# Graph attention layer followed by sliced token attention over nodes

A Trainium2 kernel in raw Bass, and a series of changes to it. Each change is traced through the code, then its result is given.

The kernel normalises node tiles on DVE, turns and projects them on PE, and stores the projected rows in the DRAM `table`. In the main loop Pool gathers the rows of each edge group into one of `NB` = 4 slots, ACT forms exponentials and scales part of the rows, PE sums them with one-hot matmuls into `SUMS`, and DVE merges the sums into `acc`. Tiles whose edges are complete pass through the activation, a second normalisation and the slice softmax inside the same loop, and their token sums gather in `TOK`. After the loop come the remaining tiles, the attention between tokens and the final product that is added to `xs`. PSUM is held as eight full banks under several names, and counting semaphores order the five engines; `keep_busy` issues dummy matmuls whose result is not used.

## The inputs

The reference program's inputs, by name, type and shape:

~~~text
x: float32 [3125, 256]
src: int32 [53125]
dst: int32 [53125]
L0_gnn_W: float32 [256, 256]
L0_gnn_att_src: float32 [4, 64]
L0_gnn_att_dst: float32 [4, 64]
L0_gnn_bias: float32 [256]
L0_ffn_W_fx: float32 [256, 512]
L0_ffn_b_fx: float32 [512]
L0_ffn_W_x: float32 [256, 512]
L0_ffn_b_x: float32 [512]
L0_ffn_W_slice: float32 [64, 64]
L0_ffn_b_slice: float32 [64]
L0_ffn_W_q: float32 [64, 64]
L0_ffn_W_k: float32 [64, 64]
L0_ffn_W_v: float32 [64, 64]
L0_ffn_W_out: float32 [512, 256]
L0_ffn_b_out: float32 [256]
L0_ffn_temperature: float32 [1, 8, 1, 1]
~~~

## The kernel

This version passes the check below. Parts that the changes do not touch are left out, as marked.

~~~python
from contextlib import ExitStack
import concourse.bass as bass
from concourse import mybir
F32 = mybir.dt.float32
BF16 = mybir.dt.bfloat16
I32 = mybir.dt.int32
ALU = mybir.AluOpType
ACT = mybir.ActivationFunctionType
X = mybir.AxisListType.X
XY = mybir.AxisListType.XY
P = 128
ROW = 512
CPG = 8
GE = CPG * P
SPREAD = 60.0
EPS = 1e-5
class Own:
    def __init__(self, eng, sem, base):
        self.eng, self.sem, self.base, self.k = eng, sem, base, 0
    def add(self, ins):
        ins.then_inc(self.sem, 1)
        self.k += 1
    def wait(self):
        self.eng.wait_ge(self.sem, self.base + self.k)
class Chain:
    def __init__(self, eng, sem):
        self.eng, self.sem, self.base, self.k = eng, sem, 0, 0
    def add(self, ins):
        ins.then_inc(self.sem, 1)
        self.k += 1
        return ins
    def wait(self):
        self.eng.wait_ge(self.sem, self.base + self.k)
def build(nc, x, src, dst, W, att_src, att_dst, gbias, W_fx, b_fx, W_x, b_x, W_slice, b_slice,
          W_q, W_k, W_v, W_out, b_out, temperature, out):
    N, D = x.shape
    E = src.shape[0]
    H, C = att_src.shape
    FH = temperature.shape[1]
    G = W_slice.shape[1]
    HG = FH * G
    NT = -(-N // P)
    LAST = N - (NT - 1) * P
    NG = -(-E // GE)
    NG += NG % 2
    ROWS = NG * GE // ROW
    FULL = E // ROW
    REST = E - FULL * ROW
    TW = D + H
    AW = D + 2 * H
    RPG = GE // ROW
    NB = 4
    PAD_BASE = (ROWS // 32) * 32 if ROWS % 32 else ROWS - 32
    assert D == 256 and H * C == D and HG == 512 and G == 64 and NT % 2 == 1 and NG % NB == 0 and ROWS <= P
    assert FULL >= PAD_BASE and LAST < P
    table = nc.dram_tensor("table", [NT * P, TW], F32, kind="Internal").ap()
    slots_d = nc.dram_tensor("slots_d", [ROWS, ROW], BF16, kind="Internal").ap()
    ctx = ExitStack()
    with ctx:
        def sb(name, shape, dt=F32):
            return ctx.enter_context(nc.sbuf_tensor(name, shape, dt))
        def sem(name):
            return ctx.enter_context(nc.semaphore(name))
        bank = [ctx.enter_context(nc.psum_tensor(f"bank{i}", [P, 512], F32)) for i in range(8)]
# ... lines 65 to 155 left out
        ACH = 3
        NCH = ROWS * 4
        dst_d = nc.dram_tensor("dst_d", [NCH, P], F32, kind="Internal").ap()
        BIG = 1e30
# ... lines 160 to 215 left out
        TOK = [bank[j // 2][:, (j % 2) * D:(j % 2 + 1) * D] for j in range(4)]
        SUMS, LOOK, WP, LOGIT, ELU, TR = (bank[i] for i in (2, 3, 4, 5, 6, 7))
        TL = 2
        NI = NG // NB
        TPI = NB // 2
        IN_LOOP = TPI * (NI - TL)
        assert NT - IN_LOOP == 3 and IN_LOOP % 2 == 0
        XB = 6
        XL = -(-(NT - 1) // XB) + 1
        EDGE_AT = 2 * (NT // 4)
        wself = bank[7][:, 0:NT * H].rearrange("p (t h) -> p t h", h=H)
        first_of = [i * XB for i in range(XL - 1)] + [NT - 1, NT]
        def tiles_of(i):
            return slice(first_of[i], first_of[i + 1])
        def flat(a):
            return a.rearrange("p a b -> p (a b)")
        VWO = (4, 5, 3, 7)
        def logits_of(t):
            return LOGIT if t % 2 == 0 else SUMS
        def runs(t):
            return not isinstance(t, int) or t >= 0
        def by_head(a):
            return a.rearrange("p (h g) -> p h g", g=G)
        def over_slices(a):
            return a.unsqueeze(2).broadcast_to((a.shape[0], FH, G))
        def abs3(blk):
            return ab3[:, bass.ds(blk, 1), :, :].rearrange("p t e c -> p (t e c)")
        block = ctx.enter_context(nc.Block())
        @block.sync
        def _(sp):
# ... lines 246 to 249 left out
            sp.wait_ge(s_pool, 1)
            sp.dma_start(xs[0:LAST, NT - 1, :], x[(NT - 1) * P:N, :]).then_inc(s_x[XL - 1], 16)
            sp.dma_start(Wx[:, :, :], W_x.rearrange("(k p) n -> p k n", p=P)).then_inc(s_w2, 16)
            sp.dma_start(Ws2[0:G, :], W_slice).then_inc(s_w2, 16)
            sp.dma_start(Ws2[G:P, :], W_slice).then_inc(s_w2, 16)
            sp.dma_start(bxT[:, :], b_x.rearrange("(h c) -> c h", c=G), allow_slow_non_contiguous=True).then_inc(s_w2, 16)
            sp.dma_start(bsl[:, :], b_slice.rearrange("(a n) -> a n", a=1)).then_inc(s_w2, 16)
            sp.dma_start(tmp8[:, :], temperature.rearrange("a h b c -> (a b c) h").broadcast_to((P, FH))).then_inc(s_w2, 16)
# ... lines 258 to 262 left out
            def put(t):
                sp.wait_ge(s_xpc, t + 1)
                sp.dma_start(table[bass.ds(t * P, P), :], acc[:, bass.ds(t, 1), 0:TW]).then_inc(s_tab, 16)
            with sp.Fori(0, EDGE_AT) as t:
                put(t)
# ... lines 268 to 271 left out
            def spread_slots(g, b):
                if not isinstance(g, int) or g >= 2:
                    sp.wait_ge(s_ot, g - 1)
                sp.dma_start(db[:, b, :], slots_d.rearrange("(g r) c -> g (r c)", r=RPG)[bass.ds(g, 1), :]
                             .broadcast_to((P, GE))).then_inc(s_db[b], 16)
# ... lines 277 to 285 left out
            with sp.Else():
                sp.dma_start(dst_d.rearrange("(r i) c -> r (i c)", i=4), edf[:, :]).then_inc(x_dst, 16)
                sp.wait_ge(x_dst, 16)
                with sp.Fori(0, 2 * NT) as n:
                    with sp.Fori(0, NCH) as k:
                        sp.wait_ge(x_go, n * NCH + k + 1)
                        sp.dma_start(xdst, dst_d[bass.ds(k, 1), :].broadcast_to((P, P))).then_inc(x_db, 16)
            def store(t, b, n):
                sp.wait_ge(s_yo, t + 1)
                sp.dma_start(out[bass.ds(t * P, n), :], y[0:n, b, :]).then_inc(s_st[b], 16)
            with sp.Fori(0, NT // 2) as i:
                for u in range(2):
# ... lines 298 to 302 left out
        def _(pool):
# ... lines 304 to 310 left out
            pool.affine_select(out=ident[:, :], in_=ident[:, :], compare_op=ALU.not_equal, fill=1.0, base=0,
                               pattern=[[-1, P]], channel_multiplier=1).then_inc(s_const, 1)
            pool.tensor_copy(lane[:, :], lane_i[:, :]).then_inc(s_const, 1)
            pool.tensor_copy(cols[:, :], cols_i[:, :]).then_inc(s_const, 1)
            pool.memset(ones[:, :], 1.0).then_inc(s_const, 1)
            pool.memset(onesb[:, :], 1.0).then_inc(s_const, 1)
            pool.memset(acc[:, NT, :], 0.0).then_inc(s_const, 1)
            pool.memset(ab3[:, NT, :, :], 0.0).then_inc(s_const, 1)
            pool.memset(blb[:, :], 0.0).then_inc(s_const, 1)
            pool.wait_ge(s_tab, 16 * NT)
            def gather(g, b):
                if not isinstance(g, int) or g >= NB:
                    pool.wait_ge(s_mm, g - NB + 1)
                pool.wait_ge(s_ix, g + 1)
                pool.sem_inc(s_turn, 1)
                for c in range(CPG):
                    pool.indirect_dma_start(
                        gt[:, b, c, :], None, table,
                        bass.IndirectOffsetOnAxis(idxg[:, b, c:c + 1], 0)).then_inc(s_gat[b], 16)
            pool.wait_ge(s_flag, 1)
            general = pool.value_load(flag[0:1, 0:1], min_val=0, max_val=1)
            with pool.If(general == 0):
                for g in range(NB):
                    gather(g, g)
                with pool.Fori(1, NG // NB) as i:
                    for u in range(NB):
                        gather(NB * i + u, u)
            with pool.Else():
                with pool.Fori(0, 2 * NT) as n:
                    with pool.Fori(0, NG) as m:
                        for u in range(CPG):
                            pool.wait_ge(x_ix, n * NCH + CPG * m + u + 1)
                            pool.sem_inc(x_turn, 1)
                            pool.indirect_dma_start(xrow, None, table, bass.IndirectOffsetOnAxis(idxg[:, 0, 0:1], 0)).then_inc(x_gat[u], 16)
                            pool.wait_ge(x_gat[u], 16 * (n * NG + m + 1))
                            pool.sem_inc(x_got, 1)
        @block.scalar
        def _(act):
# ... lines 349 to 358 left out
            def deviation(i):
                act.wait_ge(s_var, i + 1)
                act.activation(rstd[:, tiles_of(i)], mv[:, tiles_of(i), 1], ACT.Sqrt).then_inc(s_sd, 1)
            def evac_xT(t, b):
                act.wait_ge(s_xnT, t + 1)
                act.copy(xT[:, b, :], pT[b][:, 0:D]).then_inc(s_xTc, 1)
            def take(t, b):
                act.wait_ge(s_xp, t + 1)
                act.copy(flat(acc[:, bass.ds(t, 1), :]), bank[5 + b][:, 0:AW]).then_inc(s_xpc, 1)
            deviation(0)
            evac_xT(0, 0)
# ... lines 370 to 377 left out
            act.wait_ge(s_idx, 1)
            act.copy(idxg[:, :, :].rearrange("p b c -> p (b c)"), idx[:, 0:NB * CPG]).then_inc(s_ix, NB)
            act.wait_ge(s_ea, 1)
            act.activation(ab[:, :, :], uv[:, :, :], ACT.Exp).then_inc(s_ex, 1)
            act.activation(wself, su[:, :, :], ACT.Exp).then_inc(s_ex, 1)
            for k in range(2):
                act.wait_ge(s_wxT, k + 1)
                act.copy(WxT[:, :, k * P:(k + 1) * P], bank[k][:, :].rearrange("p (j n) -> p j n", j=4)).then_inc(s_wxTc, 1)
            def half_a(t):
                act.wait_ge(s_rd, t + 1)
                for h in range(H):
                    last = act.activation(ELU[:, h * C:(h + 1) * C], flat(acc[:, bass.ds(t, 1), h * C:(h + 1) * C]), ACT.Copy, scale=rden[:, h:h + 1])
                last.then_inc(s_zz, 1)
            def elu(t):
                act.wait_ge(s_z, t + 1)
                act.activation(zr[:, :], z[:, :], ACT.Relu, scale=-1.0).then_inc(s_r, 1)
                act.wait_ge(s_r, t + 1)
                act.activation(ELU[:, 0:D], zr[:, :], ACT.Exp, scale=-1.0).then_inc(s_e, 1)
            def root(t, n):
                act.wait_ge(s_var2, t + 1)
                act.activation(sdf[:, 0:n], mvf[:, 0:n, 1], ACT.Sqrt).then_inc(s_sd2, 1)
            def turn(t):
                act.wait_ge(s_n2T, t + 1)
                act.copy(xTf[:, :], TR[:, 0:D]).then_inc(s_n2c, 1)
            def exps(t, LOGIT=LOGIT):
                act.wait_ge(s_nm, t + 1)
                for h in range(FH):
                    s = slice(h * G, (h + 1) * G)
                    last = act.activation(LOGIT[:, s], LOGIT[:, s], ACT.Exp, bias=mx[:, h:h + 1], accum_out=sm[:, h:h + 1])
                last.then_inc(s_exl, 1)
            def close(t, n=P, TR=TR):
                act.wait_ge(s_swT, t + 1)
                for j in range(4):
                    last = act.activation(swT[:, j, bass.ds(t * P, n)], TR[:, j * P:j * P + n], ACT.Copy,
                                          accum_out=flat(nrt[:, bass.ds(t, 1), j:j + 1]))
                last.then_inc(s_swc, 1)
            def pick(g, u):
                act.copy(idxg[:, u, :], idx[:, bass.ds(g * CPG, CPG)]).then_inc(s_ix, 1)
            def rates(i, u):
                g, b = NB * i + u, u % 2
                if not (isinstance(i, int) and g < 2):
                    act.wait_ge(s_we, g - 1)
                act.wait_ge(s_gat[u], 16 * CPG * (i + 1))
                act.activation(ee[:, b, :, 0:H], gt[:, u, :, D:D + H], ACT.Exp, bias=nG[:, 0:1])
                act.activation(ee[:, b, :, H:2 * H], gt[:, u, :, D:D + H], ACT.Exp, bias=nG[:, 1:2], scale=0.2).then_inc(s_ee, 1)
            def scale(i, u):
                g = NB * i + u
                act.wait_ge(s_wg, g + 1)
                for c in range(CPG - ACH, CPG):
                    for h in range(H):
                        r = gt[:, u, c, h * C:(h + 1) * C]
                        last = act.activation(r, r, ACT.Copy, scale=gt[:, u, c, D + h:D + h + 1])
                last.then_inc(s_sca, 1)
            def iteration(i):
                for u in range(NB):
                    t = TPI * (i - TL) + u // 2
                    rates(i, u)
                    if not isinstance(i, int) or i < NI - 1:
                        pick(NB * (i + 1) + u, u)
                    if u % 2 == 0:
                        if runs(t):
                            half_a(t)
                        scale(i, u)
                        if runs(t - 3):
                            close(t - 3)
                        if runs(t):
                            elu(t)
                    else:
                        if runs(t - 2):
                            turn(t - 2)
                        scale(i, u)
                        if runs(t - 2):
                            exps(t - 2)
                        if u == NB - 1 and runs(t):
                            root(t, 2)
            act.wait_ge(s_flag, 1)
            general = act.value_load(flag[0:1, 0:1], min_val=0, max_val=1)
            with act.If(general == 0):
                for i in range(TL + 2):
                    iteration(i)
                with act.Fori(TL + 2, NI - 1) as i:
                    iteration(i)
                iteration(NI - 1)
                t = IN_LOOP
                half_a(t)
                turn(t - 2)
                elu(t)
                close(t - 3, TR=LOOK)
# ... lines 466 to 484 left out
            with act.Else():
                def pick1(q, k):
                    act.wait_ge(x_go, q + 1)
                    act.copy(idxg[:, 0, 0:1], idx_of(k)).then_inc(x_ix, 1)
                with act.Fori(0, NT) as j:
                    with act.Fori(0, NCH) as k:
# ... lines 491 to 497 left out
                def tiles(t, n, rows=P):
                    for k in range(n):
                        half_a(t + k)
                        elu(t + k)
                    root(t + n - 1, n)
                    for k in range(n):
                        turn(t + k)
                        exps(t + k)
                        close(t + k, rows)
                tiles(0, 2)
                with act.Fori(1, NT // 2) as i:
                    tiles(2 * i, 2)
                tiles(NT - 1, 1, LAST)
            act.wait_ge(s_fp, 1)
            act.copy(tokT[:, 0, :], bank[4][:, :]).then_inc(s_fa, 1)
            act.wait_ge(s_fp, 3)
            act.copy(nrow, bank[7][0:1, :]).then_inc(s_fa, 1)
            act.wait_ge(s_fp, 4)
            act.copy(stT[:, 0:HG // 2], bank[0][0:G, 0:HG // 2]).then_inc(s_fa, 1)
            act.wait_ge(s_fp, 6)
            act.copy(qkv[:, 0, :], bank[1][0:G, :]).then_inc(s_fa, 1)
            act.wait_ge(s_fp, 8)
            act.copy(qkv[:, 2, :], bank[6][0:G, :]).then_inc(s_fa, 1)
            for i in range(4):
                act.wait_ge(s_fp, 10 + i)
                act.copy(vwo[:, 2 * i:2 * i + 2, :], bank[VWO[i]][0:G, :].rearrange("p (h n) -> p h n", h=2)).then_inc(s_fa, 1)
                if i == 0:
                    act.wait_ge(s_fd, 4)
                    act.activation(at_e[:, :], at_s[:, :], ACT.Exp, scale=float(G) ** -0.5).then_inc(s_fa, 1)
            act.wait_ge(s_fd, 6)
            act.wait_ge(s_fp, 17)
            for j in range(2, 4):
                last = act.activation(Z[:, j, :], bank[0][:, (j % 2) * D:(j % 2 + 1) * D], ACT.Copy, scale=rz[:, j:j + 1])
            last.then_inc(s_fa, 1)
            def ffn2(t, b, n=P):
                if not isinstance(t, int) or t >= 2:
                    act.wait_ge(s_y, t - 1)
                act.copy(swb[:, b, :, 0:n], swT[:, :, bass.ds(t * P, n)]).then_inc(s_cp, 1)
            for t in range(2):
                ffn2(t, t)
            with act.Fori(1, NT // 2) as i:
                for u in range(2):
                    ffn2(2 * i + u, u)
            ffn2(NT - 1, 0, LAST)
        @block.tensor
        def _(pe):
            mm_ = nc.tensor.matmul
            def turn(t, b):
                pe.wait_ge(s_xn, t + 1)
                if not isinstance(t, int) or t >= 2:
                    pe.wait_ge(s_xTc, t - 1)
                for k in range(2):
                    last = nc.tensor.transpose(pT[b][:, k * P:(k + 1) * P], xn[:, b, k * P:(k + 1) * P], ident[:, :])
                last.then_inc(s_xnT, 1)
            def proj(t, b):
                pe.wait_ge(s_xTc, t + 1)
                if not isinstance(t, int) or t >= 2:
                    pe.wait_ge(s_xpc, t - 1)
                for k in range(2):
                    last = mm_(bank[5 + b][:, 0:AW], xT[:, b, k * P:(k + 1) * P], Wg[:, k, :], start=(k == 0), stop=(k == 1))
                last.then_inc(s_xp, 1)
            pe.wait_ge(s_const, 4)
            turn(0, 0)
            turn(1, 1)
            pe.wait_ge(s_watt, 2)
            proj(0, 0)
            turn(2, 0)
            proj(1, 1)
            with pe.Fori(1, EDGE_AT // 2) as i:
                for u in range(2):
                    turn(2 * i + u + 1, 1 - u)
                    proj(2 * i + u, u)
            pe.wait_ge(s_ef, 5)
            for i in range(4):
# ... lines 572 to 582 left out
            pe.wait_ge(s_gm, 1)
            mm_(bank[3][:, 0:NG], ones[0:1, :], gmf[:, :], start=True, stop=True).then_inc(s_gmT, 1)
            pe.wait_ge(s_r2, 1)
            nc.tensor.transpose(bank[5][0:2, 0:P], r2[:, :], ident[:, :]).then_inc(s_r2T, 1)
            pe.wait_ge(s_dg, 1)
            mm_(bank[6][:, 0:2], ones[0:2, :], dg2[:, :], start=True, stop=True).then_inc(s_G, 1)
            pe.wait_ge(s_edge, 1)
            pe.wait_ge(s_w2, 16 * 12)
# ... lines 591 to 605 left out
            def lookup(i, u):
                g, b = NB * i + u, u % 2
                pe.wait_ge(s_ot, g + 1)
                pe.wait_ge(s_ts, g + 1)
                if not (isinstance(i, int) and g == 0):
                    pe.wait_ge(s_ab, g)
                for c in range(CPG):
                    last = mm_(LOOK[:, c * 24:(c + 1) * 24], ot[:, b, c * P:(c + 1) * P], tsl[:, b, :], start=True, stop=True)
                last.then_inc(s_lk, 1)
            def sums(i, u):
                g, b = NB * i + u, u % 2
                pe.wait_ge(s_oh, g + 1)
                pe.wait_ge(s_sc, g + 1)
                pe.wait_ge(s_sca, g + 1)
                if not (isinstance(i, int) and g == 0):
                    pe.wait_ge(s_mg, g)
                for c in range(CPG):
                    last = mm_(SUMS[:, 0:D + H], oh[:, b, c, :], gt[:, u, c, 0:D + H], start=(c == 0), stop=(c == CPG - 1))
                last.then_inc(s_mm, 1)
            def keep_busy(n, bank=WP):
                for _ in range(n):
                    mm_(bank[:, :], onesb[:, :], blb[:, :], start=True, stop=True)
            def half_b(t, b, LOGIT=LOGIT, own_bank=False):
                pe.wait_ge(s_n2, t + 1)
                if not own_bank and not (isinstance(t, int) and t == 0):
                    pe.wait_ge(s_swc, t)
                for k in range(2):
                    last = nc.tensor.transpose(TR[:, k * P:(k + 1) * P], xn[:, b, k * P:(k + 1) * P], ident[:, :])
                last.then_inc(s_n2T, 1)
                mm_(LOGIT[:, :], onesb[:, :], blb[:, :], start=True, stop=False)
                pe.wait_ge(s_n2c, t + 1)
                for k in range(2):
                    last = mm_(LOGIT[:, :], xTf[:, k * P:(k + 1) * P], Wl[:, k, :], start=False, stop=(k == 1))
                last.then_inc(s_lg, 1)
            def close(t, b, n=P, TR=TR):
                pe.wait_ge(s_sw, t + 1)
                if TR is LOOK:
                    pe.wait_ge(s_swc, t)
                for j in range(4):
                    last = nc.tensor.transpose(TR[:, j * P:(j + 1) * P], sw[:, j * P:(j + 1) * P], ident[:, :])
                last.then_inc(s_swT, 1)
                for j in range(4):
                    last = mm_(TOK[j], sw[0:n, j * P:(j + 1) * P], xn[0:n, b, :], start=(isinstance(t, int) and t == 0 and j % 2 == 0),
                               stop=(isinstance(t, int) and t == NT - 1), skip_group_check=True)
                last.then_inc(s_tok, 1)
            def iteration(i):
                for u in range(NB):
                    if not (isinstance(i, int) and i == NI - 1 and u == NB - 1):
                        lookup(i + (u + 1) // NB, (u + 1) % NB)
                    t = TPI * (i - TL) + u // 2
                    if u % 2 == 0 and runs(t - 3):
                        close(t - 3, (u // 2 + 1) % 2)
                    if u % 2 == 1 and runs(t - 2):
                        half_b(t - 2, u // 2)
                    sums(i, u)
            pe.wait_ge(s_flag, 1)
            general = pe.value_load(flag[0:1, 0:1], min_val=0, max_val=1)
            with pe.If(general == 0):
                lookup(0, 0)
                for i in range(TL + 2):
                    iteration(i)
                with pe.Fori(TL + 2, NI - 1) as i:
                    iteration(i)
                iteration(NI - 1)
                pe.wait_ge(s_ab, NG)
                close(IN_LOOP - 3, 1, TR=LOOK)
                half_b(IN_LOOP - 2, 0, logits_of(IN_LOOP - 2), True)
                pe.wait_ge(s_mg, NG)
                half_b(IN_LOOP - 1, 1, logits_of(IN_LOOP - 1), True)
                keep_busy(2)
                close(IN_LOOP - 2, 0, TR=LOOK)
                keep_busy(10)
                close(IN_LOOP - 1, 1, TR=LOOK)
                keep_busy(4)
                half_b(IN_LOOP, 0, logits_of(IN_LOOP), True)
                for t in range(IN_LOOP, NT):
                    if t + 1 < NT:
                        half_b(t + 1, (t + 1) % 2, logits_of(t + 1), True)
                    keep_busy(2)
                    close(t, t % 2, P if t < NT - 1 else LAST, TR=LOOK)
            with pe.Else():
                with pe.Fori(0, NT) as j:
                    with pe.Fori(0, NCH) as k:
                        pe.wait_ge(x_diag, NCH * j + k + 1)
                        mm_(bank[0][:, 0:H * P], ones[:, :], xdiag, start=True, stop=True).then_inc(x_bc, 1)
                    pe.wait_ge(x_self, j + 1)
                    pe.sem_inc(x_turn_p, 1)
                    with pe.Fori(0, NCH) as k:
# ... lines 694 to 696 left out
                        pe.wait_ge(x_rows, NCH * j + k + 1)
                        mm_(bank[3][:, 0:D + H], xhotT, xrow[:, 0:D + H], start=True, stop=True).then_inc(x_sum, 1)
                def tile(t, b, n=P):
                    half_b(t, b)
                    close(t, b, n)
                for t in range(2):
                    tile(t, t)
                with pe.Fori(1, NT // 2) as i:
                    for u in range(2):
                        tile(2 * i + u, u)
                tile(NT - 1, 0, LAST)
            keep_busy(6)
            pe.wait_ge(s_f, 1)
            pe.wait_ge(s_swc, NT)
            for k in range(2):
                for j in range(4):
                    last = nc.tensor.transpose(bank[4 + k][:, j * P:(j + 1) * P], tokn[:, j, k * P:(k + 1) * P], ident[:, :])
                last.then_inc(s_fp, 1)
            for j in range(4):
                last = nc.tensor.transpose(bank[7][0:1, j * P:(j + 1) * P], tokn[:, j, D:D + 1], ident[:, :])
            last.then_inc(s_fp, 1)
            pe.wait_ge(s_fa, 2)
            pe.wait_ge(s_fd, 1)
            for h in range(FH):
                s = slice(h * G, (h + 1) * G)
                o = slice((h % 4) * G, (h % 4 + 1) * G)
                for k in range(2):
                    mm_(bank[3 * (h // 4)][0:G, o], Wf[:, k, s], tokT[:, k, s], start=(k == 0), stop=False)
                last = mm_(bank[3 * (h // 4)][0:G, o], bf[:, s], nrow[:, s], start=False, stop=True)
                if h % 4 == 3:
                    last.then_inc(s_fp, 1)
            pe.wait_ge(s_fa, 3)
            pe.wait_ge(s_fd, 2)
            for i, k in enumerate((1, 2, 6)):
                mm_(bank[k][0:G, :], Wq[:, i, :], stT, start=True, stop=True).then_inc(s_fp, 1)
            pe.wait_ge(s_fa, 4)
            pe.wait_ge(s_fd, 3)
            for h in range(FH):
                s = slice(h * G, (h + 1) * G)
                last = mm_(bank[0][0:G, s], qkv[:, 0, s], qkv[:, 1, s], start=True, stop=True)
            last.then_inc(s_fp, 1)
            pe.wait_ge(s_fa, 5)
            for h in range(FH):
                last = mm_(bank[VWO[h // 2]][0:G, (h % 2) * D:(h % 2 + 1) * D], qkv[:, 2, h * G:(h + 1) * G], Wo[:, h, :], start=True, stop=True)
                if h % 2 == 1:
                    last.then_inc(s_fp, 1)
            pe.wait_ge(s_fa, 7)
            for h in range(FH):
                s = slice(h * G, (h + 1) * G)
                last = nc.tensor.transpose(bank[1][0:G, s], at_e[:, s], ident[0:G, 0:G])
            last.then_inc(s_fp, 1)
            pe.wait_ge(s_fd, 5)
            for h in range(FH):
                o, j = G * (h % 2), h // 2
                last = mm_(bank[2][o:o + G, j:j + 1], at_T[:, h * G:(h + 1) * G], ones[0:G, 0:1], start=True, stop=True)
            last.then_inc(s_fp, 1)
            pe.wait_ge(s_fa, 10)
            for h in range(FH):
                o, j = G * (h % 2), h // 2
                last = mm_(bank[6 - 6 * (j // 2)][o:o + G, (j % 2) * D:(j % 2 + 1) * D], at_T[:, h * G:(h + 1) * G], vwo[:, h, :],
                           start=True, stop=True)
                if h % 4 == 3:
                    last.then_inc(s_fp, 1)
            def ffn2(t, b, n=P):
                pe.wait_ge(s_cp, t + 1)
                if not isinstance(t, int) or t >= 2:
                    pe.wait_ge(s_yo, t - 1)
                for j in range(4):
                    last = mm_(bank[b][0:n, 0:D], swb[:, b, j, 0:n], Z[:, j, :], start=(j == 0), stop=(j == 3))
                last.then_inc(s_y, 1)
            pe.wait_ge(s_fd, 7)
            pe.wait_ge(s_fa, 11)
            for t in range(2):
                ffn2(t, t)
            with pe.Fori(1, NT // 2) as i:
                for u in range(2):
                    ffn2(2 * i + u, u)
            ffn2(NT - 1, 0, LAST)
        @block.vector
        def _(v):
            own = Chain(v, s_dv)
            v.memset(ed[PAD_BASE:ROWS, :], N).then_inc(s_pad, 1)
            v.memset(es[PAD_BASE:ROWS, :], 0).then_inc(s_pad, 1)
            def attention_weights():
                v.wait_ge(s_w, 16 * 3)
                for i in range(2):
                    for k in range(2):
                        own.add(v.tensor_tensor(watt[:, k, :], Wg[:, k, 0:D], attb[:, i, :], ALU.mult))
                    own.wait()
                    v.tensor_reduce(Wg[:, :, D + i * H:D + (i + 1) * H],
                                    watt[:, :, :].rearrange("p k (h c) -> p k h c", c=C), X, ALU.add).then_inc(s_watt, 1)
                    v.wait_ge(s_watt, i + 1)
            def moments(i):
                tiles = range(NT)[tiles_of(i)]
                v.wait_ge(s_x[i], 16)
                for t in tiles:
                    own.add(v.bn_stats(st[:, t, :], xs[:, t, :]))
                own.wait()
                for t in tiles:
                    own.add(v.bn_aggr(mv[:, t, :], st[:, t, :]))
                own.wait()
                v.tensor_scalar(mv[:, tiles_of(i), 1], mv[:, tiles_of(i), 1], EPS, None, ALU.add).then_inc(s_var, 1)
            def inverse(i):
                v.wait_ge(s_sd, i + 1)
                own.add(v.reciprocal(rstd[:, tiles_of(i)], rstd[:, tiles_of(i)]))
                own.wait()
            def norm(t, b):
                if t >= 2:
                    v.wait_ge(s_xnT, t - 1)
                v.tensor_scalar(xn[:, b, 0:D], xs[:, t, :], mv[:, t, 0:1], rstd[:, t:t + 1], ALU.subtract, ALU.mult).then_inc(s_xn, 1)
            def edge_rows():
                v.wait_ge(s_ed, 32)
                own.add(v.tensor_scalar(emi[:, :], ed[:, :], P - 1, None, ALU.bitwise_and))
                own.add(v.tensor_copy(edf[:, :], ed[:, :]))
                v.wait_ge(s_es, 32)
                v.tensor_copy(esf[:, :], es[:, :]).then_inc(s_ef, 1)
                own.wait()
                v.tensor_copy(emf[:, :], emi[:, :]).then_inc(s_ef, 1)
                v.tensor_copy(emb[:, :], emi[:, :]).then_inc(s_ef, 1)
                v.tensor_reduce(mm[:, 0:1], edf[:, :], X, ALU.min).then_inc(s_ef, 1)
                v.tensor_reduce(mm[:, 1:2], edf[:, :], X, ALU.max).then_inc(s_ef, 1)
            def edge_chunks():
                v.wait_ge(s_const, 8)
                v.wait_ge(s_thr, 1)
                own.add(v.tensor_copy(thr[:, :], thr_i[:, :]))
# ... lines 822 to 857 left out
            own.add(v.tensor_reduce(r2[:, 0:1], a_src, XY, ALU.max))
            v.tensor_reduce(r2[:, 1:2], a_src, XY, ALU.min, negate=True).then_inc(s_r2, 1)
            own.wait()
            own.add(v.tensor_tensor(su[:, :, :], a_src, a_dst, ALU.add))
# ... lines 862 to 864 left out
            own.wait()
            v.tensor_scalar(dg2[:, :], ident[0:2, 0:2], g2[:, :], None, ALU.mult).then_inc(s_dg, 1)
            v.wait_ge(s_G, 1)
            own.add(v.tensor_copy(Gb[:, :], bank[6][:, 0:2]))
# ... lines 869 to 923 left out
            def a1(t):
                v.reciprocal(rden[:, :], flat(acc[:, bass.ds(t, 1), D:D + H])).then_inc(s_rd, 1)
            def a2(t):
                v.wait_ge(s_zz, t + 1)
                v.tensor_tensor(z[:, :], ELU[:, 0:D], gb[:, :], ALU.add).then_inc(s_z, 1)
# ... lines 929 to 946 left out
            def b0(p, n):
                v.wait_ge(s_sd2, p + 1)
                v.reciprocal(sdf[:, 0:n], sdf[:, 0:n]).then_inc(s_rs, 1)
                v.wait_ge(s_rs, p + 1)
            def b1(t, b, k):
                if not isinstance(t, int) or t >= 2:
                    v.wait_ge(s_tok, t - 1)
                v.tensor_scalar(xn[:, b, :], flat(xs[:, bass.ds(t, 1), :]), mvf[:, k, 0:1], sdf[:, k:k + 1],
                                ALU.subtract, ALU.mult).then_inc(s_n2, 1)
            def b2(t, LOGIT=LOGIT):
                v.wait_ge(s_lg, t + 1)
                v.tensor_reduce(mx[:, :], by_head(LOGIT[:, :]), X, ALU.max, negate=True).then_inc(s_nm, 1)
            def b3(t, LOGIT=LOGIT):
                o = Own(v, s_ownB, t)
                v.wait_ge(s_exl, t + 1)
                o.add(v.reciprocal(sm[:, :], sm[:, :]))
                o.wait()
                if not (isinstance(t, int) and t == 0):
                    v.wait_ge(s_tok, t)
                v.tensor_tensor(by_head(sw[:, :]), by_head(LOGIT[:, :]), over_slices(sm[:, :]), ALU.mult).then_inc(s_sw, 1)
            def quick():
                mine = Chain(v, s_quick)
# ... lines 969 to 986 left out
                def hot(i, u):
# ... lines 988 to 992 left out
                    if not first:
                        v.wait_ge(s_lk, g - 1)
                    v.tensor_scalar(tsa[:, b, :], abs3(blk), mhi[:, bass.ds(g, 1)], None, ALU.mult).then_inc(s_ta, 1)
                    v.tensor_scalar(ot[:, b, :], db[:, b, :], lane[:, :], None, ALU.is_equal).then_inc(s_ot, 1)
                    v.wait_ge(s_ta, g + 1)
                    v.scalar_tensor_tensor(tsl[:, b, :], abs3(blk + 1), mlo[:, bass.ds(g, 1)], tsa[:, b, :],
                                           ALU.mult, ALU.add).then_inc(s_ts, 1)
                def hot2(i, u):
                    g, b = NB * i + u, u % 2
                    if not (isinstance(i, int) and g < 2):
                        v.wait_ge(s_mm, g - 1)
                    v.tensor_tensor(oh[:, b, :, :], cols[:, :].unsqueeze(1).broadcast_to((P, CPG, P)),
                                    slot[:, bass.ds(g * CPG, CPG)].unsqueeze(2).broadcast_to((P, CPG, P)), ALU.is_equal).then_inc(s_oh, 1)
                def weigh(i, u, t=None):
                    g, b = NB * i + u, u % 2
                    v.wait_ge(s_lk, g + 1)
                    v.tensor_reduce(abe[:, b, :, :], LOOK[:, 0:CPG * 24].rearrange("p (c e k) -> p c e k", c=CPG, k=3), X, ALU.add).then_inc(s_ab, 1)
                    v.wait_ge(s_ee, g + 1)
                    v.wait_ge(s_ab, g + 1)
                    v.tensor_tensor(we[:, b, :, :], abe[:, b, :, :], ee[:, b, :, :], ALU.mult).then_inc(s_we, 1)
                    v.wait_ge(s_we, g + 1)
                    wp = WP[:, b * 32:b * 32 + CPG * H].rearrange("p (c h) -> p c h", h=H)
# ... lines 1015 to 1024 left out
                def merge(i, u, blk=None):
                    g, b = NB * i + u, u % 2
                    if blk is None:
                        blk = v.value_load(gblk[0:1, bass.ds(g, 1)], min_val=0, max_val=NT - 1)
                    v.wait_ge(s_mm, g + 1)
                    if not (isinstance(i, int) and g == 0):
                        v.wait_ge(s_mg, g)
                    for m, k in ((mhi, 0), (mlo, 1)):
                        a = flat(acc[:, bass.ds(blk + k, 1), 0:D + H])
                        last = v.scalar_tensor_tensor(a, SUMS[:, 0:D + H], m[:, bass.ds(g, 1)], a, ALU.mult, ALU.add)
                    last.then_inc(s_mg, 1)
                def iteration(i):
                    for u in range(NB):
                        more = not (isinstance(i, int) and i == NI - 1 and u == NB - 1)
                        t = TPI * (i - TL) + u // 2
                        k = u // 2
                        if u % 2 == 0 and runs(t):
                            a1(t)
                        if more:
                            hot(i + (u + 1) // NB, (u + 1) % NB)
                        if u % 2 == 0 and runs(t - 3):
                            b3(t - 3)
                        weigh(i, u, t if u % 2 == 1 and runs(t) else None)
                        if u % 2 == 0 and runs(t):
                            a2(t)
                        if u > 0 or not (isinstance(i, int) and i == 0):
                            merge(i - (u == 0), (u - 1) % NB, block_of[u - 1] if u >= 2 else None)
                        if u % 2 == 0 and runs(t - 2):
                            if k == 0:
                                b0(i - TL - 1, 2)
                            b1(t - 2, k, k)
                        if more:
                            hot2(i + (u + 1) // NB, (u + 1) % NB)
                        if u % 2 == 1 and runs(t - 2):
                            b2(t - 2)
# ... lines 1060 to 1099 left out
            def general_path():
                K1, K2, KB = 4, 9, 11
                PB = (K1 + K2) * NCH + KB
                xown = Own(v, x_own, 0)
                slice_weights(Chain(v, x_prep))
                def at(base, n):
                    xown.base, xown.k = base, 0
# ... lines 1107 to 1109 left out
                def arrive(q):
                    v.wait_ge(x_got, q + 1)
                    v.wait_ge(x_db, 16 * (q + 1))
                    return v.tensor_scalar(xhot, xdst, xnode[:, :], None, ALU.is_equal)
                def leaky(a):
                    xown.add(v.tensor_scalar(xs2[:, :], a, 0.2, None, ALU.mult))
                    xown.wait()
                    xown.add(v.tensor_tensor(a, a, xs2[:, :], ALU.max))
                    xown.wait()
# ... lines 1119 to 1192 left out
                def tiles(p, n):
                    for k in range(n):
                        a1(2 * p + k)
                        a2(2 * p + k)
                        for step in range(5):
                            a3(2 * p + k, k, step)
                    b0(p, n)
                    for k in range(n):
                        b1(2 * p + k, k, k)
                        b2(2 * p + k)
                        b3(2 * p + k)
                tiles(0, 2)
                with v.Fori(1, NT // 2) as i:
                    tiles(i, 2)
                tiles(NT // 2, 1)
            v.wait_ge(s_tok, NT)
            v.wait_ge(s_swc, NT)
            own.add(v.tensor_reduce(nrm[:, 0, :], nrt[:, :, :].rearrange("p t j -> p j t"), X, ALU.add))
            own.wait()
            own.add(v.tensor_scalar(nrm[:, 1, :], nrm[:, 0, :], 1e-5, None, ALU.add))
            own.wait()
            own.add(v.reciprocal(nrm[:, 1, :], nrm[:, 1, :]))
            own.wait()
            for j in range(4):
                v.tensor_scalar(tokn[:, j, 0:D], TOK[j], nrm[:, 1, j:j + 1], None, ALU.mult)
            last = v.tensor_tensor(tokn[:, :, D], nrm[:, 0, :], nrm[:, 1, :], ALU.mult)
            last.then_inc(s_f, 1)
            v.wait_ge(s_fp, 2)
            v.tensor_copy(tokT[:, 1, :], bank[5][:, :]).then_inc(s_fd, 1)
            v.wait_ge(s_fp, 5)
            v.tensor_copy(stT[:, HG // 2:HG], bank[3][0:G, 0:HG // 2]).then_inc(s_fd, 1)
            v.wait_ge(s_fp, 7)
            v.tensor_copy(qkv[:, 1, :], bank[2][0:G, :]).then_inc(s_fd, 1)
            v.wait_ge(s_fp, 9)
            own.add(v.tensor_reduce(amx[:, :], by_head(bank[0][0:G, :]), X, ALU.max))
# ... lines 1228 to 1236 left out
            v.tensor_scalar(Z[G:P, 0, :], bank[6][G:P, 0:D], rz[G:P, 0:1], None, ALU.mult)
            v.tensor_scalar(Z[:, 1, :], bank[6][:, D:2 * D], rz[:, 1:2], None, ALU.mult).then_inc(s_fd, 1)
            def ffn2(t, b, n=P):
                v.wait_ge(s_y, t + 1)
                if not isinstance(t, int) or t >= 2:
                    v.wait_ge(s_st[b], 16 * half(t))
                v.tensor_tensor(y[0:n, b, :], bank[b][0:n, 0:D], flat(xs[0:n, bass.ds(t, 1), :]), ALU.add).then_inc(s_yo, 1)
            def half(t):
                return t // 2 if isinstance(t, int) else t
            for t in range(2):
                ffn2(t, t)
            with v.Fori(1, NT // 2) as i:
                for u in range(2):
                    t = 2 * i + u
                    v.wait_ge(s_y, t + 1)
                    v.wait_ge(s_st[u], 16 * i)
                    v.tensor_tensor(y[:, u, :], bank[u][:, 0:D], flat(xs[:, bass.ds(t, 1), :]), ALU.add).then_inc(s_yo, 1)
            ffn2(NT - 1, 0, LAST)
_INS = ['x', 'src', 'dst', 'L0_gnn_W', 'L0_gnn_att_src', 'L0_gnn_att_dst', 'L0_gnn_bias', 'L0_ffn_W_fx', 'L0_ffn_b_fx',
        'L0_ffn_W_x', 'L0_ffn_b_x', 'L0_ffn_W_slice', 'L0_ffn_b_slice', 'L0_ffn_W_q', 'L0_ffn_W_k', 'L0_ffn_W_v',
        'L0_ffn_W_out', 'L0_ffn_b_out', 'L0_ffn_temperature']
def kernel(**inputs):
# ... lines 1259 to 1264 left out
    for name in _INS:
        a = _np.ascontiguousarray(inputs[name])
        arrays[f"in_{name}_dram"] = a
        args.append(nc.dram_tensor(f"in_{name}_dram", a.shape, _mybir.dt.from_np(a.dtype), kind="ExternalInput").ap())
    x = inputs['x']
    args.append(nc.dram_tensor("out_0_dram", tuple(x.shape), _mybir.dt.float32, kind="ExternalOutput").ap())
# ... lines 1271 to 1274 left out
~~~

## The check

Each version is built for the chip and then run in the instruction-level simulator with its race detector on. The run must end, and the outputs must be finite and agree with the reference within bounds. A version can fail by a data race (a PSUM bank conflict among them), a semaphore race, a deadlock, NaN or inf, wrong values, a read of memory that it has not written, or a refusal by the build. The simulator fills memory that was never written with NaN and refuses most reads of bytes that still belong to an earlier tile.

## Change 1, to the kernel above

~~~diff
--- before.py
+++ after.py
@@ -556,7 +556,11 @@
                 for k in range(2):
                     last = mm_(bank[5 + b][:, 0:AW], xT[:, b, k * P:(k + 1) * P], Wg[:, k, :], start=(k == 0), stop=(k == 1))
                 last.then_inc(s_xp, 1)
-            pe.wait_ge(s_const, 4)
+            def keep_busy(n):
+                for _ in range(n):
+                    mm_(WP[:, :], onesb[:, :], blb[:, :], start=True, stop=True)
+            pe.wait_ge(s_const, 8)
+            keep_busy(16)
             turn(0, 0)
             turn(1, 1)
             pe.wait_ge(s_watt, 2)
~~~

The change adds an earlier `keep_busy` that writes `WP`, raises PE's opening wait on `s_const` from 4 to 8, and issues 16 dummy matmuls before `turn(0, 0)`. Two things are to be checked: whether `s_const` reaches 8 only after `onesb` and `blb` are written and without needing PE, and whether no other engine uses the bank of `WP` while these matmuls run.

Pool's printed lines raise `s_const` eight times: on `ident`, `lane`, `cols`, `ones`, `onesb`, `acc[:, NT, :]`, `ab3[:, NT, :, :]` and `blb`. `onesb` is the fifth and `blb` the eighth, so a count of 8 takes in both operands. After the fourth come four memsets, the last of them the eighth, and no wait stands between them. `pool.wait_ge(s_tab, 16 * NT)`, which does need PE's projections, comes after them, so the longer wait closes no circle.

`WP` is `bank[4]`. The sixteen matmuls are PE's first instructions, and PE raises no semaphore until the last transpose of `turn(0, 0)` adds to `s_xnT`. The Trainium skill's TensorE page states that matmuls complete in program order. An engine released by a PE count is therefore behind all sixteen: `evac_xT(0, 0)` waits for `s_xnT` at 1, whichever bank `pT[0]` occupies, and `weigh` reaches `WP` only behind `s_lk`, a later PE count. No dummy stands after `turn(0, 0)` here, so ACT's first read meets no PE write of theirs.

Verdict: it passes the check.

Result: the version passed the check.

## Change 2, on top of change 1

This one passes the check and is taken as given; a later change starts from it.

~~~diff
--- before.py
+++ after.py
@@ -626,9 +626,6 @@
                 for c in range(CPG):
                     last = mm_(SUMS[:, 0:D + H], oh[:, b, c, :], gt[:, u, c, 0:D + H], start=(c == 0), stop=(c == CPG - 1))
                 last.then_inc(s_mm, 1)
-            def keep_busy(n, bank=WP):
-                for _ in range(n):
-                    mm_(bank[:, :], onesb[:, :], blb[:, :], start=True, stop=True)
             def half_b(t, b, LOGIT=LOGIT, own_bank=False):
                 pe.wait_ge(s_n2, t + 1)
                 if not own_bank and not (isinstance(t, int) and t == 0):
@@ -744,6 +741,7 @@
                 last = mm_(bank[VWO[h // 2]][0:G, (h % 2) * D:(h % 2 + 1) * D], qkv[:, 2, h * G:(h + 1) * G], Wo[:, h, :], start=True, stop=True)
                 if h % 2 == 1:
                     last.then_inc(s_fp, 1)
+            keep_busy(0)
             pe.wait_ge(s_fa, 7)
             for h in range(FH):
                 s = slice(h * G, (h + 1) * G)
~~~

## Change 3, on top of change 2

~~~diff
--- before.py
+++ after.py
@@ -673,7 +673,7 @@
                 half_b(IN_LOOP - 2, 0, logits_of(IN_LOOP - 2), True)
                 pe.wait_ge(s_mg, NG)
                 half_b(IN_LOOP - 1, 1, logits_of(IN_LOOP - 1), True)
-                keep_busy(2)
+                keep_busy(6)
                 close(IN_LOOP - 2, 0, TR=LOOK)
                 keep_busy(10)
                 close(IN_LOOP - 1, 1, TR=LOOK)
@@ -682,7 +682,7 @@
                 for t in range(IN_LOOP, NT):
                     if t + 1 < NT:
                         half_b(t + 1, (t + 1) % 2, logits_of(t + 1), True)
-                    keep_busy(2)
+                    keep_busy(6)
                     close(t, t % 2, P if t < NT - 1 else LAST, TR=LOOK)
             with pe.Else():
                 with pe.Fori(0, NT) as j:
~~~

The change raises two `keep_busy` counts after the main loop from 2 to 6, one before `close(IN_LOOP - 2, ...)` and one in the loop over the last tiles. Two things are to be checked: whether no other engine reads or writes `WP` while the added matmuls run, and whether `close` and `half_b` are ordered by semaphores alone and not by the number of dummy matmuls.

`WP` is `bank[4]`. DVE reaches it in `weigh`; `weigh(NI - 1, 3)` is queued ahead of `merge(NI - 1, 2)`, which lifts `s_mg` to NG - 1. PE has passed `pe.wait_ge(s_mg, NG)` before the first changed line, and VectorE's queue is strict FIFO, so those accesses are over. ACT's copy from `bank[4]` waits for `s_fp` at 1, raised by transposes behind every dummy in PE's queue. The sixteen added matmuls, four plus four in each of three passes, carry no wait and no `then_inc`. They stand between the same two semaphore actions as the pair already there, so every access ordered against that pair is ordered against them.

`close` with `TR=LOOK` waits for `s_sw` at t + 1 and `s_swc` at t; `half_b` waits for `s_n2` and `s_n2c` at t + 1. These counts guard `sw`, `LOOK`, `xn` and `xTf` however long the dummies take. A dummy's `start=True` clears written-bits in bank 4 alone, while `TOK` accumulates in banks 0 and 1.

Verdict: it passes the check.

Result: the version passed the check.

## Change 4, to the kernel above

~~~diff
--- before.py
+++ after.py
@@ -327,15 +327,17 @@
                     pool.indirect_dma_start(
                         gt[:, b, c, :], None, table,
                         bass.IndirectOffsetOnAxis(idxg[:, b, c:c + 1], 0)).then_inc(s_gat[b], 16)
+            for g in range(NB):
+                gather(g, g)
             pool.wait_ge(s_flag, 1)
             general = pool.value_load(flag[0:1, 0:1], min_val=0, max_val=1)
             with pool.If(general == 0):
-                for g in range(NB):
-                    gather(g, g)
                 with pool.Fori(1, NG // NB) as i:
                     for u in range(NB):
                         gather(NB * i + u, u)
             with pool.Else():
+                for b in range(NB):
+                    pool.wait_ge(s_gat[b], 16 * CPG)
                 with pool.Fori(0, 2 * NT) as n:
                     with pool.Fori(0, NG) as m:
                         for u in range(CPG):
@@ -431,13 +433,15 @@
             def iteration(i):
                 for u in range(NB):
                     t = TPI * (i - TL) + u // 2
-                    rates(i, u)
+                    more = not (isinstance(i, int) and i == NI - 1 and u == NB - 1)
                     if not isinstance(i, int) or i < NI - 1:
                         pick(NB * (i + 1) + u, u)
                     if u % 2 == 0:
                         if runs(t):
                             half_a(t)
                         scale(i, u)
+                        if more:
+                            rates(i + (u + 1) // NB, (u + 1) % NB)
                         if runs(t - 3):
                             close(t - 3)
                         if runs(t):
@@ -446,6 +450,8 @@
                         if runs(t - 2):
                             turn(t - 2)
                         scale(i, u)
+                        if more:
+                            rates(i + (u + 1) // NB, (u + 1) % NB)
                         if runs(t - 2):
                             exps(t - 2)
                         if u == NB - 1 and runs(t):
@@ -706,7 +712,8 @@
                         tile(2 * i + u, u)
                 tile(NT - 1, 0, LAST)
             keep_busy(6)
-            pe.wait_ge(s_f, 1)
+            pe.wait_ge(s_f, 2)
+            pe.wait_ge(s_fa, 1)
             pe.wait_ge(s_swc, NT)
             for k in range(2):
                 for j in range(4):
@@ -715,7 +722,7 @@
             for j in range(4):
                 last = nc.tensor.transpose(bank[7][0:1, j * P:(j + 1) * P], tokn[:, j, D:D + 1], ident[:, :])
             last.then_inc(s_fp, 1)
-            pe.wait_ge(s_fa, 2)
+            pe.wait_ge(s_fa, 3)
             pe.wait_ge(s_fd, 1)
             for h in range(FH):
                 s = slice(h * G, (h + 1) * G)
@@ -725,22 +732,22 @@
                 last = mm_(bank[3 * (h // 4)][0:G, o], bf[:, s], nrow[:, s], start=False, stop=True)
                 if h % 4 == 3:
                     last.then_inc(s_fp, 1)
-            pe.wait_ge(s_fa, 3)
+            pe.wait_ge(s_fa, 4)
             pe.wait_ge(s_fd, 2)
             for i, k in enumerate((1, 2, 6)):
                 mm_(bank[k][0:G, :], Wq[:, i, :], stT, start=True, stop=True).then_inc(s_fp, 1)
-            pe.wait_ge(s_fa, 4)
+            pe.wait_ge(s_fa, 5)
             pe.wait_ge(s_fd, 3)
             for h in range(FH):
                 s = slice(h * G, (h + 1) * G)
                 last = mm_(bank[0][0:G, s], qkv[:, 0, s], qkv[:, 1, s], start=True, stop=True)
             last.then_inc(s_fp, 1)
-            pe.wait_ge(s_fa, 5)
+            pe.wait_ge(s_fa, 6)
             for h in range(FH):
                 last = mm_(bank[VWO[h // 2]][0:G, (h % 2) * D:(h % 2 + 1) * D], qkv[:, 2, h * G:(h + 1) * G], Wo[:, h, :], start=True, stop=True)
                 if h % 2 == 1:
                     last.then_inc(s_fp, 1)
-            pe.wait_ge(s_fa, 7)
+            pe.wait_ge(s_fa, 8)
             for h in range(FH):
                 s = slice(h * G, (h + 1) * G)
                 last = nc.tensor.transpose(bank[1][0:G, s], at_e[:, s], ident[0:G, 0:G])
@@ -750,7 +757,7 @@
                 o, j = G * (h % 2), h // 2
                 last = mm_(bank[2][o:o + G, j:j + 1], at_T[:, h * G:(h + 1) * G], ones[0:G, 0:1], start=True, stop=True)
             last.then_inc(s_fp, 1)
-            pe.wait_ge(s_fa, 10)
+            pe.wait_ge(s_fa, 11)
             for h in range(FH):
                 o, j = G * (h % 2), h // 2
                 last = mm_(bank[6 - 6 * (j // 2)][o:o + G, (j % 2) * D:(j % 2 + 1) * D], at_T[:, h * G:(h + 1) * G], vwo[:, h, :],
@@ -765,7 +772,7 @@
                     last = mm_(bank[b][0:n, 0:D], swb[:, b, j, 0:n], Z[:, j, :], start=(j == 0), stop=(j == 3))
                 last.then_inc(s_y, 1)
             pe.wait_ge(s_fd, 7)
-            pe.wait_ge(s_fa, 11)
+            pe.wait_ge(s_fa, 12)
             for t in range(2):
                 ffn2(t, t)
             with pe.Fori(1, NT // 2) as i:
@@ -1205,7 +1212,6 @@
                 with v.Fori(1, NT // 2) as i:
                     tiles(i, 2)
                 tiles(NT // 2, 1)
-            v.wait_ge(s_tok, NT)
             v.wait_ge(s_swc, NT)
             own.add(v.tensor_reduce(nrm[:, 0, :], nrt[:, :, :].rearrange("p t j -> p j t"), X, ALU.add))
             own.wait()
@@ -1213,9 +1219,10 @@
             own.wait()
             own.add(v.reciprocal(nrm[:, 1, :], nrm[:, 1, :]))
             own.wait()
-            for j in range(4):
-                v.tensor_scalar(tokn[:, j, 0:D], TOK[j], nrm[:, 1, j:j + 1], None, ALU.mult)
-            last = v.tensor_tensor(tokn[:, :, D], nrm[:, 0, :], nrm[:, 1, :], ALU.mult)
+            v.tensor_tensor(tokn[:, :, D], nrm[:, 0, :], nrm[:, 1, :], ALU.mult).then_inc(s_f, 1)
+            v.wait_ge(s_tok, NT)
+            for j in range(2):
+                last = v.tensor_scalar(tokn[:, j, 0:D], TOK[j], nrm[:, 1, j:j + 1], None, ALU.mult)
             last.then_inc(s_f, 1)
             v.wait_ge(s_fp, 2)
             v.tensor_copy(tokT[:, 1, :], bank[5][:, :]).then_inc(s_fd, 1)
~~~

The change hoists the first gathers above the path test, issues each group's `rates` after the preceding group's `scale`, and splits the `tokn` writes with renumbered `s_f` and `s_fa` waits. Two things are to be checked: whether every group's `s_ee` increment can arrive before `scale` needs that group's `s_wg`, and whether `tokn[:, 2:4, 0:D]` and the `s_fa` count that PE first waits for have a producer ahead of `s_fp`.

`iteration` now calls `rates(i + (u + 1) // NB, (u + 1) % NB)`, and the `general == 0` branch still opens with `for i in range(TL + 2)`. Groups 1 to NG - 1 get a `rates` call; group 0 gets none. The first `s_ee` increment sits in `rates(0, 1)`, behind `scale(0, 0)`.

`rates` also held ACT's wait on `s_gat[u]`. Pool's `gather(0, 0)` issues eight indirect DMAs that read `idxg[:, 0, c:c + 1]`, each adding 16 to `s_gat[0]`. The Trainium skill's DMA page lets only that full count show completion. At i = 0, u = 0 ACT first runs `pick(4, 0)`, overwriting `idxg[:, 0, :]`. From the copy that raised `s_ix` to this point ACT waits on `s_ea`, `s_wxT` and `s_flag`, never on `s_gat[0]`. The write races the index reads.

At the second place `tokn` slots 2 and 3 have lost their writer, and `pe.wait_ge(s_fa, 1)` precedes the transposes that raise `s_fp`, for which ACT waits before its first `s_fa`. That circle lies after the edge loop, and `scale(0, 0)`, which would stall for want of group 0's `s_ee`, stands behind `pick(4, 0)`, so the race comes first.

Verdict: it fails with a data race.

Result: the version failed with a data race.

~~~text
RaceCondition: Single-core race (core 0)
WRITE(idxg) without proper synchronization with prior op READ(idxg) that updates s_gat0 to 16, but this WRITE only waited on s_gat0 >= 0.
Prior Instruction I-265 :  PL DMACopy out=[dt.float32@gt_r_set:[[8320, 128], [1, 260]]] in=[dt.float32@table_set:[[260, 3200], [1, 260]], dt.int32@idxg_set:[[32, 128], [1, 1]], R[Pool_last_index_263]] queue=qPoolDynamic mode=Copy oob_is_err=True cce_op=AluOpType.bypass single_packet=False ant_dge_precooked=False  update:S[s_gat0]+=16
Current Instruction I-816 : ACT TensorCopy out=[dt.int32@idxg_set:[[32, 128], [1, 8]]] in=[dt.int32@idx_set+32:[[416, 128], [1, 8]]]  update:S[s_ix]++1
~~~
